# A change to a kernel

A Trainium2 kernel in raw Bass. Each change is traced through the code before it is run; then its result is given, and at the end why.

## The inputs

The reference program's inputs, by name, type and shape:

~~~text
x: float32 [8, 512, 512]
ctx_768: float32 [8, 120, 384]
mask_BxS2_bk0: bool [8, 120]
g_xattn: float32 [2]
g_ffn: float32 [2]
L0_xattn_ln_x_g: float32 [384]
L0_xattn_ln_x_b: float32 [384]
L0_xattn_ln_l_g: float32 [512]
L0_xattn_ln_l_b: float32 [512]
L0_xattn_qn_g: float32 [64]
L0_xattn_kn_g: float32 [64]
L0_xattn_Wq: float32 [512, 512]
L0_xattn_Wkv: float32 [1024, 384]
L0_xattn_Wlkv: float32 [1024, 512]
L0_xattn_Wo: float32 [512, 512]
L0_xattn_bo: float32 [512]
L0_ffn_scores: float32 [2048, 8]
L0_ffn_expert_weights: float32 [2048, 2]
L0_ffn_expert_indices: int32 [2048, 2]
L0_ffn_w1: float32 [8, 512, 2048]
L0_ffn_w2: float32 [8, 2048, 512]
L0_ffn_bias: float32 [512]
L1_xattn_wq: float32 [512, 512]
L1_xattn_bq: float32 [512]
L1_xattn_wk: float32 [384, 512]
L1_xattn_bk: float32 [512]
L1_xattn_wv: float32 [384, 512]
L1_xattn_bv: float32 [512]
L1_xattn_wo: float32 [512, 512]
L1_xattn_bo: float32 [512]
L1_ffn_gate_w: float32 [8, 512]
L1_ffn_w1: float32 [8, 512, 1024]
L1_ffn_w2: float32 [8, 1024, 512]
L1_ffn_w3: float32 [8, 512, 1024]
~~~

## The kernel

This version passes the check below. Parts that the changes do not touch are left out, as marked.

~~~python
from contextlib import ExitStack
import concourse.bass as bass
from concourse import mybir
F32 = mybir.dt.float32
F32R = mybir.dt.float32r
BF16 = mybir.dt.bfloat16
I32 = mybir.dt.int32
U8 = mybir.dt.uint8
ALU = mybir.AluOpType
ACT = mybir.ActivationFunctionType
AX = mybir.AxisListType
P = 128
D = 512
DC = D // P
B, S = 8, 512
QT = S // P
NTOK = B * S
CL, CD = 120, 384
CC = CD // P
KEYS = S + CL
EPS = 1e-5
E = 8
ROWS = 256
TOK0 = 2048
NA0 = 2 * TOK0 // P
NA1 = 2 * NTOK // P
NT0 = 2 * TOK0 // ROWS + E - 1
NT1 = 2 * NTOK // ROWS + E - 1
FF0, FF1 = 2048, 1024
MASKED = -1e30
class Count:
    def __init__(self, ctx, nc, name, per, credit=0):
        self.sem = ctx.enter_context(nc.semaphore(name))
        self.per, self.credit = per, credit
    def have(self, b, j):
        return b * self.per + (j + 1 + self.credit)
    def back(self, b, j, depth):
        assert self.credit >= depth
        return b * self.per + (j + 1 + self.credit - depth)
def ds(a, n):
    return bass.ds(a, n)
class Semaphores:
    def __init__(self, nc):
        self.nc, self.all = nc, []
    def enter_context(self, made):
        self.all.append(made.__enter__())
        return self.all[-1]
# ... lines 48 to 50 left out
class Core:
    pass
def setup(nc, k, ins):
    with ExitStack() as ctx:
# ... lines 55 to 63 stand in the diff
                pool.memset(k.halfneg[:, :], -0.5)
                pool.iota(k.iota_e[:, :], [[1, E]], base=0, channel_multiplier=0,
                          allow_small_or_imprecise_dtypes=True)
                pool.iota(k.iota_p[:, :], [[1, P]], base=0, channel_multiplier=0,
                          allow_small_or_imprecise_dtypes=True)
                pool.iota(k.tokcol[:, :], [[P, B * QT]], base=0, channel_multiplier=1,
                          allow_small_or_imprecise_dtypes=True)
                pool.wait_ge(zeroed, 2)
                pool.affine_select(out=k.ident[:, :], in_=k.ident[:, :], compare_op=ALU.not_equal, fill=1.0,
                                   base=0, pattern=[[-1, P]], channel_multiplier=1).then_inc(masks, 1)
                pool.affine_select(out=k.tri[:, :], in_=k.tri[:, :], compare_op=ALU.is_gt, fill=0.0,
                                   base=0, pattern=[[1, P]], channel_multiplier=-1).then_inc(masks, 1)
                pool.wait_ge(masks, 2)
            @block.sync
# ... lines 78 to 83 stand in the diff
                act.activation(k.gate[:, :], graw[:, :], ACT.Tanh).then_inc(tanhed, 1)
                act.wait_ge(tanhed, 1)
H0 = 8
DH0 = D // H0
# ... lines 88 to 98 left out
def attention0(nc, k, ins):
    sems = Semaphores(nc)
    with ExitStack() as ctx:
        sb = lambda n, s, d=F32: ctx.enter_context(nc.sbuf_tensor("a0_" + n, s, d))
        sem = lambda n: sems.enter_context(nc.semaphore("a0_" + n))
# ... lines 104 to 108 left out
        X, XC = sb("X", [P, QT, D]), sb("XC", [P, CD])
# ... lines 110 to 118 left out
        OT, R = sb("OT", [P, 2, DC, S]), sb("R", [P, QT, D])
# ... lines 120 to 125 left out
        x_in = [sem(f"x_in{t}") for t in range(QT + 1)]
        r_in = [sem(f"r_in{t}") for t in range(QT)]
        r_stored = [sem(f"r_stored{t}") for t in range(QT)]
        bn_step, stat, veps_step, rst, y_ready = sem("bn_step"), sem("stat"), sem("veps_step"), sem("rst"), sem("y_ready")
# ... lines 130 to 138 left out
        def there(b, f):
            kind, i = f
# ... lines 141 to 158 left out
        with nc.Block() as block:
            @block.sync
            def _(sp):
# ... lines 162 to 194 left out
            def _(pool):
                def root(n, t):
                    rows, i = rows_of(t), 5 * n + t
                    grow, plus = (1.0, EPS) if t == QT else (1.0 + EPS, EPS * EPS)
                    pool.wait_ge(stat, i + 1)
                    pool.nop(nofuse=True)
                    pool.tensor_scalar(veps[0:rows, t:t + 1], mv[0:rows, t, 1:2], grow, plus, ALU.mult, ALU.add).then_inc(veps_step, 1)
                    pool.wait_ge(veps_step, i + 1)
                    pool.tensor_tensor(rstd[0:rows, t:t + 1], veps[0:rows, t:t + 1], k.halfneg[0:rows, 0:1],
                                       ALU.pow).then_inc(rst, 1)
# ... lines 205 to 234 left out
            def _(pe):
# ... lines 236 to 265 left out
                def do(b, f):
                    kind, t = f
# ... lines 268 to 330 left out
            def _(act):
# ... lines 332 to 346 left out
                def empty(b, f):
                    kind, t = f
# ... lines 349 to 401 left out
            def _(dve):
# ... lines 403 to 413 left out
                def top(b, s, r):
# ... lines 415 to 418 left out
                def share(b, s, r):
# ... lines 420 to 438 left out
                def scale(b, t):
# ... lines 440 to 464 left out
                for b in bodies:
                    for s in range(STEPS):
# ... lines 467 to 481 left out
                            for t in NORM_AT.get(s, ()):
                                norm(b + 2, t)
                        for f in FILLS[s]:
# ... lines 485 to 491 stand in the diff
        sem = lambda n: k.sems.enter_context(nc.semaphore(name + n))
        tot, inc, off = sb("tot", [P, E, na]), sb("inc", [P, E, na]), sb("off", [P, E, na])
        cnt, cnt_i = sb("cnt", [P, E]), sb("cnt_i", [P, E], I32)
        tiles, tinc, base = sb("tiles", [P, E]), sb("tinc", [P, E]), sb("base", [P, E])
        slot, lo_i, hi_i = sb("slot", [P, na]), sb("lo_i", [P, na], I32), sb("hi_i", [P, na], I32)
        lo, hi = sb("lo", [P, na]), sb("hi", [P, na])
        iota_h, te = sb("iota_h", [P, nh]), sb("te", [P, nt])
# ... lines 499 to 504 stand in the diff
        built, used, inverted = sem("built"), sem("used"), sem("inverted")
        with nc.Block() as block:
            @block.gpsimd
            def _(pool):
                pool.iota(iota_h[:, :], [[1, nh]], base=0, channel_multiplier=0,
                          allow_small_or_imprecise_dtypes=True).then_inc(made, 1)
                pool.memset(one_na[:, :], 1.0).then_inc(made, 1)
                pool.wait_ge(made, 2)
            @block.tensor
            def _(pe):
                flat = onehot.rearrange("p e a -> p (e a)")
                nc.tensor.matmul(pre_b, k.tri[:, :], flat, start=True, stop=True)
                nc.tensor.matmul(tot_b, k.ones[:, :], flat, start=True, stop=True).then_inc(counted, 1)
                def invert(a, first, last, n0):
                    for q in range(RING):
                        pe.wait_ge(built, n0 + q + 1)
                        nc.tensor.matmul(inv_b, oh_lo[:, q, :], oh_hi[:, q, :], start=(first and q == 0),
                                         stop=(last and q == RING - 1), skip_group_check=True).then_inc(used, 1)
                invert(0, True, False, 0)
                with pe.Fori(1, na // RING - 1) as g:
                    invert(g, False, False, g * RING)
                invert(0, False, True, na - RING)
            @block.vector
            def _(dve):
                n = [0]
                def then(ins):
                    n[0] += 1
                    ins.then_inc(step, 1)
                    dve.wait_ge(step, n[0])
                dve.wait_ge(made, 2)
                dve.wait_ge(counted, 1)
                then(dve.tensor_copy(tot[:, :, :], tot_b.rearrange("p (e a) -> p e a", e=E)))
                for e in range(E):
                    then(dve.tensor_tensor_scan(inc[:, e, :], one_na[:, :], tot[:, e, :], 0.0, ALU.mult, ALU.add))
                then(dve.tensor_scalar(cnt_i[:, :], inc[:, :, na - 1], float(ROWS - 1), None, ALU.add))
                then(dve.tensor_scalar(cnt_i[:, :], cnt_i[:, :], ROWS.bit_length() - 1, None, ALU.logical_shift_right))
                then(dve.tensor_copy(tiles[:, :], cnt_i[:, :]))
# ... lines 542 to 552 left out
                then(dve.tensor_copy(lo[:, :], lo_i[:, :]))
                then(dve.tensor_copy(hi[:, :], hi_i[:, :]))
                then(dve.tensor_scalar(te[:, :], iota_h[:, 0:nt], tinc[:, 0:1], None, ALU.is_ge))
                for e in range(1, E):
# ... lines 557 to 566 stand in the diff
                with dve.Fori(1, na2 // RING) as g:
                    for q in range(RING):
                        dve.wait_ge(used, (g - 1) * RING + q + 1)
                        pair(g * RING + q, g * RING + q, q)
                with dve.Fori(0, na2 // RING) as g:
                    for q in range(RING):
# ... lines 573 to 579 stand in the diff
        sem = lambda n: k.sems.enter_context(nc.semaphore("rg_" + n))
        ei, ef, oh = sb("ei", [P, NA0], I32), sb("ef", [P, NA0]), sb("oh", [P, E, NA0])
        ew, loaded, step = sb("ew", [P, NA0]), sem("loaded"), sem("step")
        with nc.Block() as block:
            @block.sync
            def _(sp):
                sp.dma_start(ei[:, :], ins["ei"]).then_inc(loaded, 16)
                sp.dma_start(ew[:, :], ins["ew"]).then_inc(loaded, 16)
            @block.vector
            def _(dve):
                dve.wait_ge(loaded, 32)
                dve.tensor_copy(ef[:, :], ei[:, :]).then_inc(step, 1)
                dve.wait_ge(step, 1)
                dve.tensor_tensor(oh[:, :, :], ef[:, :].unsqueeze(1).to_broadcast([P, E, NA0]),
                                  k.iota_e[:, :].unsqueeze(2).to_broadcast([P, E, NA0]), ALU.is_equal).then_inc(step, 1)
                dve.tensor_scalar(k.w0[:, :], ew[:, :], k.gate[:, 2:3], None, ALU.mult).then_inc(step, 1)
                dve.wait_ge(step, 3)
        route(nc, k, "r0_", oh[:, :, :], NA0, NT0, k.slot0[:, :], k.idx0[:, :], k.te0[:, :])
def route_top2(nc, k):
    NT = B * QT
    with ExitStack() as ctx:
        sb = lambda n, s, d=F32: ctx.enter_context(nc.sbuf_tensor("rt_" + n, s, d))
        sem = lambda n: k.sems.enter_context(nc.semaphore("rt_" + n))
        pr, m, r = sb("pr", [P, NT, E]), sb("m", [P, NT]), sb("r", [P, NT])
# ... lines 604 to 610 stand in the diff
            def _(act):
                act.wait_ge(centred, 1)
                act.activation(pr[:, :, :], pr[:, :, :], ACT.Exp).then_inc(expd, 1)
            @block.vector
            def _(dve):
                n = [0]
                def then(ins):
                    n[0] += 1
                    ins.then_inc(step, 1)
                    dve.wait_ge(step, n[0])
                then(dve.tensor_reduce(m[:, :], k.logits[:, :, :], AX.X, ALU.max))
                dve.tensor_tensor(pr[:, :, :], k.logits[:, :, :], wide(m[:, :]), ALU.subtract).then_inc(centred, 1)
                then(dve.tensor_scalar(rank[:, :], k.iota_e[:, :], -1.0, float(E), ALU.mult, ALU.add))
                dve.wait_ge(expd, 1)
# ... lines 625 to 630 stand in the diff
                    rk = rank[:, :].unsqueeze(1).to_broadcast([P, NT, E])
                    then(dve.tensor_reduce(t, pr[:, :, :], AX.X, ALU.max))
                    then(dve.tensor_tensor(cand[:, :, :], pr[:, :, :], wide(t), ALU.is_equal))
                    then(dve.tensor_tensor(cand[:, :, :], cand[:, :, :], rk, ALU.mult))
                    then(dve.tensor_reduce(c1[:, :], cand[:, :, :], AX.X, ALU.max))
                    then(dve.tensor_tensor(cand[:, :, :], rk, wide(c1[:, :]), ALU.is_equal))
# ... lines 637 to 644 stand in the diff
    SLOTS = 8
    UP = 4
    DOWN = FC // 4
    PIECES = UP + DOWN
    PIECE = 4 * D
    gated = w_gate is not None
    fpp = ff // UP
    assert SLOTS * (1 if gated else 2) == FC and PIECES % 2 == 0
    with ExitStack() as ctx:
        sb = lambda n, s, d=F32: ctx.enter_context(nc.sbuf_tensor(name + n, s, d))
        sem = lambda n: k.sems.enter_context(nc.semaphore(name + n))
        count = lambda n, per, credit=0: Count(k.sems, nc, name + n, per, credit)
        raw = sb("raw", [P, 2, PIECE])
        WH, WL = sb("WH", [P, PIECES, PIECE], F32R), sb("WL", [P, PIECES, PIECE], F32R)
        X, Yo = sb("X", [P, MT, D]), sb("Yo", [P, MT, D])
        xh, xl = sb("xh", [P, DC, ROWS], F32R), sb("xl", [P, DC, ROWS], F32R)
# ... lines 661 to 667 stand in the diff
        up = [k.bank[:, n, :] for n in (0, 1, 4, 5)]
        warm = sb("warm", [P, 2])
        down = [k.bank[:, 2, :], k.bank[:, 3, :]]
        trb = [k.bank[:, 6, :], k.bank[:, 7, :]]
# ... lines 672 to 678 stand in the diff
        xh_step, xT_ready = count("xh_step", MT), count("xT_ready", MT, MT)
        up_done, act_done = count("up_done", SLOTS), count("act_done", SLOTS, 0 if gated else RING)
        warmed = sem("warmed")
        hf_ready, hh_step, h_ready = count("hf_ready", SLOTS, RING), count("hh_step", SLOTS), count("h_ready", SLOTS, 2)
        high_ready, w_ready = count("high_ready", PIECES), count("w_ready", PIECES, 2)
        down_done, y_ready = count("down_done", DOWN), count("y_ready", MT, MT)
# ... lines 685 to 691 left out
        with nc.Block() as block:
            @block.sync
            def _(sp):
                def load(j):
                    e = sp.value_load(te_i[0:1, ds(j, 1)], min_val=0, max_val=E - 1)
                    for p in range(PIECES):
                        sp.wait_ge(w_ready.sem, w_ready.back(j, p, 2))
                        sp.nop(nofuse=True)
                        if p < UP:
                            for g, w in enumerate((w_up, w_gate) if gated else (w_up,)):
                                sp.dma_start(cols(raw, p % 2)[:, g, :, :],
                                             w[ds(e, 1), :, fpp * p:fpp * p + fpp].rearrange("o (c p) n -> p (o c) n", p=P))\
                                    .then_inc(raw_in[p % 2], 16)
                        else:
                            q = p - UP
                            sp.dma_start(raw[:, p % 2, :].rearrange("p (c n) -> p c n", n=D),
                                         w_down[ds(e, 1), 4 * P * q:4 * P * (q + 1), :].rearrange("o (c p) n -> p (o c) n", p=P))\
                                .then_inc(raw_in[p % 2], 16)
                with sp.Fori(0, nt) as j:
# ... lines 711 to 717 stand in the diff
                    pool.nop(nofuse=True)
# ... lines 719 to 731 stand in the diff
                def turn(j):
                    for m in range(MT):
                        pe.wait_ge(x_ready.sem, x_ready.have(j, m))
                        pe.wait_ge(xT_ready.sem, xT_ready.back(j, m, MT))
# ... lines 736 to 739 left out
                def body(j, more):
                    pe.wait_ge(xT_ready.sem, xT_ready.have(j, MT - 1))
                    for n in range(SLOTS):
                        pc = n // 2
                        if n % 2 == 0:
                            pe.wait_ge(w_ready.sem, w_ready.have(j, pc))
                        pe.wait_ge(bank_read.sem, bank_read.back(j, n, RING))
# ... lines 747 to 756 left out
                    pe.wait_ge(y_ready.sem, y_ready.back(j, MT - 1, MT))
                    for pc in range(UP, PIECES):
                        pe.wait_ge(w_ready.sem, w_ready.have(j, pc))
                        for q in range(4):
                            f = 4 * (pc - UP) + q
                            n, o = (f, 0) if gated else (f // 2, f % 2 * ROWS)
                            pe.wait_ge(h_ready.sem, h_ready.have(j, n))
# ... lines 764 to 768 left out
                                                          stop=(f == FC - 1 and i == 2))
                        mm.then_inc(down_done.sem, 1)
                tiles(pe, body)
# ... lines 772 to 779 stand in the diff
                        if p < UP:
                            act.wait_ge(up_done.sem, up_done.have(j, 2 * p + 1) - SLOTS)
                        else:
                            act.wait_ge(down_done.sem, down_done.have(j, p - UP) - DOWN)
# ... lines 784 to 786 left out
                    act.activation(WH[:, p, :], raw[:, s, :], ACT.Copy).then_inc(high_ready.sem, 1)
# ... lines 788 to 790 left out
                def body(j, more):
                    act.activation(warm[:, 1:2], warm[:, 0:1], ACT.Silu if gated else ACT.Gelu)
                    for n in range(SLOTS):
                        act.wait_ge(up_done.sem, up_done.have(j, n))
                        used = hf_ready if gated else h_ready
                        act.wait_ge(used.sem, used.back(j, n, 2))
                        if gated:
                            act.activation(sil[:, n % 2, :], up[n % RING][:, 0:ROWS], ACT.Silu).then_inc(act_done.sem, 1)
                        else:
                            act.activation(hf[:, n % 2, :], up[n % RING], ACT.Gelu).then_inc(act_done.sem, 1)
                        if more and n % 2 == 1:
                            split(j + 1, n // 2)
# ... lines 803 to 808 stand in the diff
                        act.activation(Yo[:, m, :], down[m], ACT.Copy).then_inc(y_ready.sem, 1)
                    act.wait_ge(y_ready.sem, y_ready.have(j, MT - 1))
# ... lines 811 to 817 stand in the diff
                    dve.sem_inc(c.sem, c.credit)
                dve.memset(warm[:, :], 0.0).then_inc(warmed, 1)
                def split(j, p):
                    dve.wait_ge(high_ready.sem, high_ready.have(j, p))
                    dve.tensor_tensor(WL[:, p, :], raw[:, p % 2, :], WH[:, p, :].bitcast(F32), ALU.subtract)\
                        .then_inc(w_ready.sem, 1)
                def norm(j):
# ... lines 825 to 830 stand in the diff
                        dve.bn_aggr(mv[:, m, :], bst[:, m, :]).then_inc(stat.sem, 1)
                def scale(j):
                    dve.wait_ge(rst.sem, rst.have(j, 0))
                    for m in range(MT):
                        dve.tensor_scalar(X[:, m, :], X[:, m, :], mv[:, m, 0:1], rstd[:, m:m + 1],
                                          ALU.subtract, ALU.mult).then_inc(x_ready.sem, 1)
                def columns(j):
                    for m in range(MT):
                        c = slice(m * P, m * P + P)
                        dve.wait_ge(x_read.sem, x_read.have(j, m))
                        dve.tensor_copy(xh[:, :, c], trb[m].rearrange("p (c n) -> p c n", c=DC)).then_inc(xh_step.sem, 1)
                        dve.wait_ge(xh_step.sem, xh_step.have(j, m))
                        dve.tensor_tensor(xl[:, :, c], trb[m].rearrange("p (c n) -> p c n", c=DC), xh[:, :, c].bitcast(F32),
                                          ALU.subtract).then_inc(xT_ready.sem, 1)
                norm(0)
                scale(0)
                columns(0)
# ... lines 848 to 853 stand in the diff
                            dve.wait_ge(h_ready.sem, h_ready.back(j, n, 2))
                            dve.tensor_tensor(hf[:, n % 2, :], up[n % RING][:, ROWS:2 * ROWS], sil[:, n % 2, :], ALU.mult)\
                                .then_inc(hf_ready.sem, 1)
                            dve.wait_ge(hf_ready.sem, hf_ready.have(j, n))
                        dve.tensor_copy(hh[:, n, :], hf[:, n % 2, :]).then_inc(hh_step.sem, 1)
                        dve.wait_ge(hh_step.sem, hh_step.have(j, n))
# ... lines 860 to 876 left out
ORDER = (4, 5, 6, 7, 0, 1, 2, 3)
PLAIN = 4
# ... lines 879 to 890 left out
def attention1(nc, k, ins):
    sems = Semaphores(nc)
    with ExitStack() as ctx:
        sb = lambda n, s, d=F32: ctx.enter_context(nc.sbuf_tensor("a1_" + n, s, d))
        sem = lambda n: sems.enter_context(nc.semaphore("a1_" + n))
# ... lines 896 to 900 left out
        X, Y, G = sb("X", [P, 4, QT, D]), sb("Y", [P, QT, D]), sb("G", [P, 2, 2, D])
# ... lines 902 to 919 left out
        x_in = [[sem(f"x_in{r}{t}") for t in range(QT)] for r in range(2)]
        x3_stored = [sem(f"x3_stored{t}") for t in range(QT)]
        g_in = [[sem(f"g_in{s}{c}") for c in range(2)] for s in range(2)]
        x_biased, half_summed, x2_ready = sem("x_biased"), sem("half_summed"), sem("x2_ready")
        bn_step, stat, veps_step, rst, y_ready = sem("bn_step"), sem("stat"), sem("veps_step"), sem("rst"), sem("y_ready")
# ... lines 925 to 928 left out
        s_done, max_done, centred, exp_done = sem("s_done"), sem("max_done"), sem("centred"), sem("exp_done")
# ... lines 930 to 948 left out
        first_row = lambda i, t: ORDER[i] * S + t * P
        softmax = lambda n: 0 <= n < B
        with nc.Block() as block:
            @block.sync
            def _(sp):
                def load_x(i):
                    for t in range(QT):
                        if i >= 2:
# ... lines 957 to 963 stand in the diff
                for dst, src in ((wk, "wk1"), (ctxT, "ctxT"), (wv, "wv1")):
                    sp.dma_start(dst, ins[src].rearrange("(c p) n -> p c n", p=P)).then_inc(kv_in, 16)
                sp.dma_start(bk[:, :], ins["bk1"]).then_inc(kv_in, 16)
                sp.dma_start(bv[:, :], ins["bv1"][None, :].to_broadcast([P, D])).then_inc(kv_in, 16)
                sp.dma_start(bf[:, :], ins["bf0"][None, :].to_broadcast([P, D])).then_inc(kv_in, 16)
                load_x(0)
                for dst, src in ((wq, "wq1"), (wo, "wo1"), (gw, "gw1")):
                    sp.dma_start(dst[:, :, :], ins[src].rearrange("(c p) n -> p c n", p=P)).then_inc(w_in, 16)
                sp.dma_start(bq[:, :], ins["bq1"]).then_inc(w_in, 16)
                sp.dma_start(bo[:, :], ins["bo1"][None, :].to_broadcast([P, D])).then_inc(w_in, 16)
                for n in bodies:
                    if -1 <= n < B - 2:
                        load_x(n + 2)
# ... lines 977 to 986 stand in the diff
                pool.wait_ge(kv_in, 16 * 6)
                pool.tensor_scalar(bf[:, :], bf[:, :], k.gate[:, 2:3], None, ALU.mult).then_inc(folded, 1)
                pool.wait_ge(folded, 1)
                def bias(i, t):
                    pool.wait_ge(x_in[i % 2][t], 16 * (i // 2 + 1))
                    pool.tensor_tensor(X[:, i % 4, t, :], X[:, i % 4, t, :], bf[:, :], ALU.add).then_inc(x_biased, 1)
                    if comb(i):
# ... lines 994 to 997 left out
                        col = ORDER[i] * QT + t
# ... lines 999 to 1002 left out
                def root(i, t):
                    a = QT * i + t + 1
                    pool.wait_ge(stat, a)
                    pool.nop(nofuse=True)
                    pool.tensor_scalar(veps[:, t:t + 1], mv[:, t, 1:2], EPS, None, ALU.add).then_inc(veps_step, 1)
                    pool.wait_ge(veps_step, a)
                    pool.tensor_tensor(rstd[:, t:t + 1], veps[:, t:t + 1], k.halfneg[:, 0:1], ALU.pow).then_inc(rst, 1)
# ... lines 1010 to 1019 left out
                def share(u):
# ... lines 1021 to 1042 left out
            def _(pe):
                pe.wait_ge(kv_in, 16 * 6)
                for j in range(2 * DC):
                    m, part = j // 2, j % 2
# ... lines 1047 to 1087 left out
                def do(n, f):
                    kind, a = f
                    i = batch_of(n, f)
                    bk_, c_ = fill(i, f)
# ... lines 1092 to 1139 left out
            def _(act):
                act.wait_ge(kv_in, 16 * 6)
                for j in range(2 * DC):
                    m, part = j // 2, j % 2
# ... lines 1144 to 1164 left out
                def empty(n, f):
                    kind, a = f
# ... lines 1167 to 1169 left out
                    bk_, c_ = fill(i, f)
# ... lines 1171 to 1197 left out
            def _(dve):
                def add(i, t):
                    x = X[:, i % 4, t, :]
                    dve.wait_ge(x_biased, QT * i + t + 1)
                    if comb(i):
                        a, g, col = QT * (i - PLAIN) + t, t % 2, ORDER[i] * QT + t
# ... lines 1204 to 1235 left out
                def result(n, f):
                    t, i = f[1], batch_of(n, f)
                    bk_, c_ = fill(i, f)
# ... lines 1239 to 1255 left out
                def logits(n, f):
                    t, i = f[1], batch_of(n, f)
                    bk_, c_ = fill(i, f)
# ... lines 1259 to 1265 left out
                for n in bodies:
                    if n == -1:
                        keep_values()
                    for s in range(STEPS1):
# ... lines 1270 to 1281 left out
                        for f in FILLS1[s]:
                            if f[0] == "o" and there(n, f):
                                result(n, f)
# ... lines 1285 to 1336 stand in the diff
def build(nc, ins, out):
    k = Core()
    with ExitStack() as ctx:
        k.sems = ctx
        sb = lambda n, s, d=F32: ctx.enter_context(nc.sbuf_tensor(n, s, d))
        k.ident, k.tri, k.ones = sb("ident", [P, P]), sb("tri", [P, P]), sb("ones", [P, P])
        k.halfneg, k.gate = sb("halfneg", [P, 16]), sb("gate", [P, 4])
        k.iota_e, k.iota_p, k.tokcol = sb("iota_e", [P, E]), sb("iota_p", [P, P]), sb("tokcol", [P, B * QT])
        k.bank = ctx.enter_context(nc.psum_tensor("bank", [P, 8, 512], F32))
# ... lines 1346 to 1364 stand in the diff
    from concourse.bass_utils import run_bass_kernel_spmd
    columns = lambda v: v.reshape(-1, P).T
    assigned = lambda v: v.reshape(-1, P, 2).transpose(1, 2, 0).reshape(P, -1)
# ... lines 1368 to 1382 left out
    nc = bacc.Bacc("TRN2", target_bir_lowering=False, num_devices=1)
    arrays, ins = {}, {}
    for name in INS:
# ... lines 1386 to 1392 stand in the diff
~~~

## The check

Each version is built for the chip and then run in the instruction-level simulator with its race detector on. The run must end, and the outputs must be finite and agree with the reference within bounds. A version can fail by a data race, a semaphore race, a deadlock, NaN or inf, wrong values, a read of memory that it has not written, or a refusal by the build. The simulator fills memory that was never written with NaN and refuses most reads of bytes that still belong to an earlier tile.

## Change 1, to the kernel above

~~~diff
--- before.py
+++ after.py
@@ -55,9 +55,11 @@
         sem = lambda n: k.sems.enter_context(nc.semaphore(n))
         zeroed, masks, loaded, tanhed = sem("zeroed"), sem("masks"), sem("setup_loaded"), sem("tanhed")
         graw = ctx.enter_context(nc.sbuf_tensor("graw", [P, 4], F32))
+        spare, blank, spared = ctx.enter_context(nc.sbuf_tensor("spare", [P, D], F32)), sem("blank"), sem("spared")
         with nc.Block() as block:
             @block.gpsimd
             def _(pool):
+                pool.memset(spare[:, :], 0.0).then_inc(blank, 1)
                 pool.memset(k.ident[:, :], 0.0).then_inc(zeroed, 1)
                 pool.memset(k.tri[:, :], 1.0).then_inc(zeroed, 1)
                 pool.memset(k.ones[:, :], 1.0)
@@ -78,6 +80,11 @@
             def _(sp):
                 sp.dma_start(graw[:, 0:2], ins["g_xattn"][None, :].to_broadcast([P, 2])).then_inc(loaded, 16)
                 sp.dma_start(graw[:, 2:4], ins["g_ffn"][None, :].to_broadcast([P, 2])).then_inc(loaded, 16)
+                sp.wait_ge(blank, 1)
+                sp.dma_start(k.x3[NTOK:NTOK + P, :], spare[:, :]).then_inc(spared, 16)
+                sp.dma_start(k.out[NTOK:NTOK + P, :], spare[:, :]).then_inc(spared, 16)
+                sp.dma_start(k.share[NTOK:NTOK + P, :], spare[:, 0:E]).then_inc(spared, 16)
+                sp.wait_ge(spared, 48)
             @block.scalar
             def _(act):
                 act.wait_ge(loaded, 32)
@@ -485,7 +492,7 @@
                             if f[0] == "o" and there(b, f):
                                 result(b, f)
     sems.give_back()
-def route(nc, k, name, onehot, na, nt, slot_i, idx_i, te_i):
+def route(nc, k, name, onehot, na, nt, slot_i, idx_i, te_i, te_hot=None):
     nh = nt * ROWS // P
     with ExitStack() as ctx:
         sb = lambda n, s, d=F32: ctx.enter_context(nc.sbuf_tensor(name + n, s, d))
@@ -499,6 +506,7 @@
         RING = 4
         oh_lo, oh_hi = sb("oh_lo", [P, RING, P]), sb("oh_hi", [P, RING, nh])
         one_na = sb("one_na", [P, na])
+        tok, empty = (sb("tok", [P, B * QT]), sb("empty", [P, nh])) if te_hot is not None else (k.tokcol, None)
         pre_b, tot_b = k.bank[:, 0, 0:E * na], k.bank[:, 1, 0:E * na]
         inv_b = k.bank[:, 2, 0:nh]
         step, made, counted = sem("step"), sem("made"), sem("counted")
@@ -557,10 +565,14 @@
                     then(dve.scalar_tensor_tensor(te[:, :], iota_h[:, 0:nt], tinc[:, e:e + 1], te[:, :], ALU.is_ge, ALU.add))
                 then(dve.tensor_scalar(te[:, :], te[:, :], float(E - 1), None, ALU.min))
                 then(dve.tensor_copy(te_i, te[0:1, :]))
+                if te_hot is not None:
+                    then(dve.tensor_tensor(te_hot, te[:, :].unsqueeze(2).to_broadcast([P, nt, E]),
+                                           k.iota_e[:, :].unsqueeze(1).to_broadcast([P, nt, E]), ALU.is_equal))
+                    then(dve.tensor_scalar(tok[:, :], k.tokcol[:, :], float(NTOK), None, ALU.subtract))
                 na2 = na // 2
-                def pair(a, tok, q):
+                def pair(a, col, q):
                     dve.tensor_scalar(oh_lo[:, q, :], k.iota_p[:, :], lo[:, ds(a, 1)], None, ALU.is_equal)
-                    dve.tensor_scalar(oh_hi[:, q, :], iota_h[:, :], hi[:, ds(a, 1)], k.tokcol[:, ds(tok, 1)],
+                    dve.tensor_scalar(oh_hi[:, q, :], iota_h[:, :], hi[:, ds(a, 1)], tok[:, ds(col, 1)],
                                       ALU.is_equal, ALU.mult).then_inc(built, 1)
                 for q in range(RING):
                     pair(q, q, q)
@@ -573,7 +585,11 @@
                         dve.wait_ge(used, na2 - RING + g * RING + q + 1)
                         pair(na2 + g * RING + q, g * RING + q, q)
                 dve.wait_ge(used, na)
-                then(dve.tensor_copy(idx_i, inv_b))
+                if te_hot is None:
+                    then(dve.tensor_copy(idx_i, inv_b))
+                else:
+                    then(dve.tensor_scalar(empty[:, :], inv_b, 0.0, k.tokcol[:, 0:1], ALU.is_equal, ALU.mult))
+                    then(dve.scalar_tensor_tensor(idx_i, inv_b, float(NTOK), empty[:, :], ALU.add, ALU.add))
 def route_given(nc, k, ins):
     with ExitStack() as ctx:
         sb = lambda n, s, d=F32: ctx.enter_context(nc.sbuf_tensor("rg_" + n, s, d))
@@ -604,7 +620,8 @@
         rank, cand, c1, oh = sb("rank", [P, E]), sb("cand", [P, NT, E]), sb("c1", [P, NT]), sb("oh", [P, E, NA1])
         top = sb("top", [P, NA1])
         step, expd = sem("step"), sem("expd")
-        centred = sem("centred")
+        centred, shared, stored = sem("centred"), sem("shared"), sem("stored")
+        part = sb("part", [P, NT, E])
         wide = lambda v: v.unsqueeze(2).to_broadcast([P, NT, E])
         with nc.Block() as block:
             @block.scalar
@@ -625,6 +642,7 @@
                 then(dve.tensor_reduce(m[:, :], pr[:, :, :], AX.X, ALU.add))
                 then(dve.reciprocal(r[:, :], m[:, :]))
                 then(dve.tensor_tensor(pr[:, :, :], pr[:, :, :], wide(r[:, :]), ALU.mult))
+                dve.tensor_scalar(part[:, :, :], pr[:, :, :], k.gate[:, 3:4], None, ALU.mult).then_inc(shared, 1)
                 for c in range(2):
                     t = top[:, c * NT:c * NT + NT]
                     hot = oh[:, :, c * NT:c * NT + NT].rearrange("p e t -> p t e")
@@ -637,8 +655,12 @@
                     then(dve.tensor_copy(hot, cand[:, :, :]))
                     if c == 0:
                         then(dve.scalar_tensor_tensor(pr[:, :, :], cand[:, :, :], -2.0, pr[:, :, :], ALU.mult, ALU.add))
-                then(dve.tensor_scalar(k.w1[:, :], top[:, :], k.gate[:, 3:4], None, ALU.mult))
-        route(nc, k, "r1_", oh[:, :, :], NA1, NT1, k.slot1[:, :], k.idx1[:, :], k.te1[:, :])
+            @block.sync
+            def _(sp):
+                sp.wait_ge(shared, 1)
+                sp.dma_start(k.share[0:NTOK, :].rearrange("(t p) e -> p t e", p=P), part[:, :, :]).then_inc(stored, 16)
+                sp.wait_ge(stored, 16)
+        route(nc, k, "r1_", oh[:, :, :], NA1, NT1, k.slot1[:, :], k.idx1[:, :], k.te1[:, :], k.te1_hot[:, :, :])
 def experts(nc, k, name, src, w_up, w_gate, w_down, ff, nt, idx_i, te_i, dst):
     MT = ROWS // P
     FC = ff // P
@@ -661,7 +683,8 @@
         HW = ROWS if gated else 2 * ROWS
         hh, hl = sb("hh", [P, SLOTS, HW], F32R), sb("hl", [P, SLOTS, HW], F32R)
         hf, sil = sb("hf", [P, 2, HW]), (sb("sil", [P, 2, ROWS]) if gated else None)
-        icol = sb("icol", [P, MT], I32)
+        icol, ocol = sb("icol", [P, MT], I32), sb("ocol", [P, MT], I32)
+        prow, pick, wnext, wcol = sb("prow", [P, MT, E]), sb("pick", [P, MT, E]), sb("wnext", [P, MT]), sb("wcol", [P, MT])
         bst, mv = sb("bst", [P, MT, 6]), sb("mv", [P, MT, 2])
         veps, rstd = sb("veps", [P, MT]), sb("rstd", [P, MT])
         RING = 4
@@ -672,7 +695,9 @@
         raw_in, x_in, y_out = [sem(f"raw_in{s}") for s in range(2)], [sem(f"x_in{m}") for m in range(MT)], sem("y_out")
         raw_step = (16 if not gated else 32)
         raw_round = UP // 2 * raw_step + DOWN // 2 * 16
-        icopied = count("icopied", 1)
+        icopied, ocopied = count("icopied", 1), count("ocopied", 1)
+        landed = sem("landed")
+        p_in, picked, wnext_ready, wcol_ready = sem("p_in"), sem("picked"), sem("wnext_ready"), sem("wcol_ready")
         stepped, stat, rst = count("bn_step", MT), count("stat", MT), count("rstd_ready", 1)
         veps_step = count("veps_step", 1)
         x_ready, x_read = count("x_ready", MT), count("x_read", MT, MT)
@@ -711,7 +736,7 @@
                     load(j)
             @block.gpsimd
             def _(pool):
-                def gather(j):
+                def fetch(j):
                     pool.wait_ge(x_read.sem, x_read.back(j, MT - 1, MT))
                     pool.tensor_copy(icol[:, :], idx_i[:, ds(j * MT, MT)]).then_inc(icopied.sem, 1)
                     pool.wait_ge(icopied.sem, icopied.have(j, 0))
@@ -719,13 +744,44 @@
                     for m in range(MT):
                         pool.indirect_dma_start(X[:, m, :], None, src, bass.IndirectOffsetOnAxis(icol[:, m:m + 1], 0))\
                             .then_inc(x_in[m], 16)
+                    if gated:
+                        for m in range(MT):
+                            pool.indirect_dma_start(prow[:, m, :], None, k.share, bass.IndirectOffsetOnAxis(icol[:, m:m + 1], 0))\
+                                .then_inc(p_in, 16)
+                def root(j):
                     pool.wait_ge(stat.sem, stat.have(j, MT - 1))
                     pool.nop(nofuse=True)
                     pool.tensor_scalar(veps[:, :], mv[:, :, 1], EPS, None, ALU.add).then_inc(veps_step.sem, 1)
                     pool.wait_ge(veps_step.sem, veps_step.have(j, 0))
                     pool.tensor_tensor(rstd[:, :], veps[:, :], k.halfneg[:, 0:MT], ALU.pow).then_inc(rst.sem, 1)
-                with pool.Fori(0, nt) as j:
-                    gather(j)
+                def scatter(j):
+                    pool.tensor_copy(ocol[:, :], idx_i[:, ds(j * MT, MT)]).then_inc(ocopied.sem, 1)
+                    pool.wait_ge(ocopied.sem, ocopied.have(j, 0))
+                    pool.nop(nofuse=True)
+                    pool.wait_ge(y_ready.sem, y_ready.have(j, MT - 1))
+                    pool.nop(nofuse=True)
+                    for m in range(MT):
+                        pool.indirect_dma_start(k.out, bass.IndirectOffsetOnAxis(ocol[:, m:m + 1], 0), Yo[:, m, :], None,
+                                                compute_op=ALU.add, oob_is_err=True).then_inc(y_out, 16)
+                    pool.wait_ge(y_out, j * 32 + 32)
+                    pool.nop(nofuse=True)
+                    pool.sem_inc(landed, 1)
+                if gated:
+                    pool.sem_inc(landed, 1)
+                    fetch(0)
+                    root(0)
+                    fetch(1)
+                    with pool.Fori(0, nt - 2) as j:
+                        root(j + 1)
+                        fetch(j + 2)
+                        scatter(j)
+                    root(nt - 1)
+                    scatter(nt - 2)
+                    scatter(nt - 1)
+                else:
+                    with pool.Fori(0, nt) as j:
+                        fetch(j)
+                        root(j)
             @block.tensor
             def _(pe):
                 pe.sem_inc(x_read.sem, x_read.credit)
@@ -772,8 +828,8 @@
             @block.scalar
             def _(act):
                 act.sem_inc(y_ready.sem, y_ready.credit)
-                act.sem_inc(y_out, 16)
                 if not gated:
+                    act.sem_inc(y_out, 16)
                     act.sem_inc(act_done.sem, act_done.credit)
                 def split(j, p, first=False):
                     if not first:
@@ -803,6 +859,15 @@
                     if more:
                         for p in range(UP, PIECES):
                             split(j + 1, p)
+                    if gated:
+                        act.wait_ge(landed, j + 1)
+                        act.nop(nofuse=True)
+                        act.wait_ge(wcol_ready, j + 1)
+                        act.nop(nofuse=True)
+                        act.wait_ge(down_done.sem, down_done.have(j, DOWN - 1))
+                        for m in range(MT):
+                            act.activation(Yo[:, m, :], down[m], ACT.Copy, scale=wcol[:, m:m + 1]).then_inc(y_ready.sem, 1)
+                        return
                     act.wait_ge(y_out, j * 16 + 16)
                     act.wait_ge(down_done.sem, down_done.have(j, DOWN - 1))
                     for m in range(MT):
@@ -811,7 +876,8 @@
                     act.dma_start(dst[ds(j * ROWS, ROWS), :].rearrange("(m p) n -> p m n", p=P), Yo[:, :, :])\
                         .then_inc(y_out, 16)
                 tiles(act, body)
-                act.wait_ge(y_out, 16 * (nt + 1))
+                if not gated:
+                    act.wait_ge(y_out, 16 * (nt + 1))
             @block.vector
             def _(dve):
                 for c in (xT_ready, h_ready, w_ready, hf_ready):
@@ -825,6 +891,12 @@
                     for m in range(MT):
                         dve.wait_ge(x_in[m], j * 16 + 16)
                         dve.bn_stats(bst[:, m, :], X[:, m, :]).then_inc(stepped.sem, 1)
+                    if gated:
+                        dve.wait_ge(p_in, j * 32 + 32)
+                        dve.tensor_tensor(pick[:, :, :], prow[:, :, :], k.te1_hot[:, ds(j, 1), :].to_broadcast([P, MT, E]), ALU.mult)\
+                            .then_inc(picked, 1)
+                        dve.wait_ge(picked, j + 1)
+                        dve.tensor_reduce(wnext[:, :], pick[:, :, :], AX.X, ALU.add).then_inc(wnext_ready, 1)
                     for m in range(MT):
                         dve.wait_ge(stepped.sem, stepped.have(j, m))
                         dve.nop(nofuse=True)
@@ -848,6 +920,11 @@
                 for p in range(PIECES):
                     split(0, p)
                 def body(j, more):
+                    if gated:
+                        dve.wait_ge(wnext_ready, j + 1)
+                        dve.wait_ge(y_ready.sem, y_ready.back(j, MT - 1, MT))
+                        dve.tensor_copy(wcol[:, :], wnext[:, :]).then_inc(wcol_ready, 1)
+                        dve.wait_ge(wcol_ready, j + 1)
                     for n in range(SLOTS):
                         dve.wait_ge(act_done.sem, act_done.have(j, n))
                         if gated:
@@ -957,7 +1034,7 @@
                             sp.wait_ge(x_biased, QT * (i - 2) + t + 1)
                             sp.nop(nofuse=True)
                         if i >= 4:
-                            sp.wait_ge(x3_stored[t], 16 * (i - 3))
+                            sp.wait_ge(x3_stored[t], 32 * (i - 3))
                             sp.nop(nofuse=True)
                             sp.wait_ge(n3_ready, QT * (i - 4) + t + 1)
                         sp.dma_start(X[:, i % 4, t, :], k.x1[first_row(i, t):first_row(i, t) + P, :]).then_inc(x_in[i % 2][t], 16)
@@ -977,10 +1054,11 @@
                     if 0 <= n - 1 < B:
                         for t in range(QT):
                             sp.wait_ge(x3_ready, QT * (n - 1) + t + 1)
-                            sp.dma_start(k.x3[first_row(n - 1, t):first_row(n - 1, t) + P, :], X[:, (n - 1) % 4, t, :])\
-                                .then_inc(x3_stored[t], 16)
+                            for dst in (k.x3, k.out):
+                                sp.dma_start(dst[first_row(n - 1, t):first_row(n - 1, t) + P, :], X[:, (n - 1) % 4, t, :])\
+                                    .then_inc(x3_stored[t], 16)
                 for t in range(QT):
-                    sp.wait_ge(x3_stored[t], 16 * B)
+                    sp.wait_ge(x3_stored[t], 32 * B)
             @block.gpsimd
             def _(pool):
                 pool.memset(kcur[:, :, :, :, :], 0.0).then_inc(kzeroed, 1)
@@ -1285,52 +1363,6 @@
                             if f[0] == "r" and there(n, f):
                                 logits(n, f)
     sems.give_back()
-def combine(nc, k, out):
-    RING = 8
-    NT = B * QT
-    with ExitStack() as ctx:
-        sb = lambda n, s, d=F32: ctx.enter_context(nc.sbuf_tensor("c_" + n, s, d))
-        sem = lambda n: k.sems.enter_context(nc.semaphore("c_" + n))
-        X, G = sb("X", [P, NT, D]), sb("G", [P, RING, 2, D])
-        x_in = [sem(f"x_in{q}") for q in range(4)]
-        g_in = [[sem(f"g_in{q}{c}") for c in range(2)] for q in range(RING)]
-        half, done, stored = sem("half"), sem("done"), sem("stored")
-        with nc.Block() as block:
-            @block.sync
-            def _(sp):
-                for q in range(4):
-                    r = NT // 4
-                    sp.dma_start(X[:, q * r:q * r + r, :], k.x3[q * r * P:(q + 1) * r * P, :].rearrange("(t p) n -> p t n", p=P))\
-                        .then_inc(x_in[q], 16)
-            @block.gpsimd
-            def _(pool):
-                for t in range(NT):
-                    if t >= RING:
-                        pool.wait_ge(done, t - RING + 1)
-                        pool.nop(nofuse=True)
-                    for c in range(2):
-                        pool.indirect_dma_start(G[:, t % RING, c, :], None, k.y1,
-                                                bass.IndirectOffsetOnAxis(k.slot1[:, c * NT + t:c * NT + t + 1], 0))\
-                            .then_inc(g_in[t % RING][c], 16)
-            @block.vector
-            def _(dve):
-                for t in range(NT):
-                    q = t % RING
-                    if t % (NT // 4) == 0:
-                        dve.wait_ge(x_in[t // (NT // 4)], 16)
-                    dve.wait_ge(g_in[q][0], 16 * (t // RING + 1))
-                    dve.scalar_tensor_tensor(X[:, t, :], G[:, q, 0, :], k.w1[:, t:t + 1], X[:, t, :], ALU.mult, ALU.add)\
-                        .then_inc(half, 1)
-                    dve.wait_ge(half, t + 1)
-                    dve.wait_ge(g_in[q][1], 16 * (t // RING + 1))
-                    dve.scalar_tensor_tensor(X[:, t, :], G[:, q, 1, :], k.w1[:, NT + t:NT + t + 1], X[:, t, :], ALU.mult, ALU.add)\
-                        .then_inc(done, 1)
-            @block.scalar
-            def _(act):
-                for t in range(NT):
-                    act.wait_ge(done, t + 1)
-                    act.dma_start(out[t * P:t * P + P, :], X[:, t, :]).then_inc(stored, 16)
-                act.wait_ge(stored, 16 * NT)
 INS = ["x", "ctx", "mask", "g_xattn", "g_ffn", "wqT", "wlkvT", "wkvT", "woT", "lng", "lnb", "lxg", "lxb",
        "qng", "kng", "bo0", "ei", "ew", "w1_0", "w2_0", "bf0", "wq1", "wk1", "wv1", "wo1", "bq1", "bk1", "bv1", "bo1",
        "gw1", "ctxT", "w1_1", "w2_1", "w3_1"]
@@ -1346,19 +1378,20 @@
         k.slot0, k.slot1 = sb("slot0", [P, NA0], I32), sb("slot1", [P, NA1], I32)
         k.idx0, k.idx1 = sb("idx0", [P, NT0 * ROWS // P], I32), sb("idx1", [P, NT1 * ROWS // P], I32)
         k.te0, k.te1 = sb("te0", [1, NT0], I32), sb("te1", [1, NT1], I32)
-        k.w0, k.w1 = sb("w0", [P, NA0]), sb("w1", [P, NA1])
+        k.w0, k.te1_hot = sb("w0", [P, NA0]), sb("te1_hot", [P, NT1, E])
         k.logits = sb("logits", [P, B * QT, E])
         dram = lambda n, rows: nc.dram_tensor(n, [rows, D], F32, kind="Internal").ap()
-        k.x1, k.x2, k.x3 = dram("x1", NTOK), dram("x2", NTOK), dram("x3", NTOK)
-        k.y0, k.y1 = dram("y0", NT0 * ROWS), dram("y1", NT1 * ROWS)
+        k.x1, k.x3 = dram("x1", NTOK), dram("x3", NTOK + P)
+        k.y0 = dram("y0", NT0 * ROWS)
+        k.share = nc.dram_tensor("share", [NTOK + P, E], F32, kind="Internal").ap()
+        k.out = out
         setup(nc, k, ins)
         attention0(nc, k, ins)
         route_given(nc, k, ins)
         experts(nc, k, "e0_", k.x1, ins["w1_0"], None, ins["w2_0"], FF0, NT0, k.idx0, k.te0, k.y0)
         attention1(nc, k, ins)
         route_top2(nc, k)
-        experts(nc, k, "e1_", k.x3, ins["w1_1"], ins["w3_1"], ins["w2_1"], FF1, NT1, k.idx1, k.te1, k.y1)
-        combine(nc, k, out)
+        experts(nc, k, "e1_", k.x3, ins["w1_1"], ins["w3_1"], ins["w2_1"], FF1, NT1, k.idx1, k.te1, None)
 def kernel(**inputs):
     import numpy as np
     import concourse.bacc as bacc
@@ -1386,7 +1419,7 @@
         v = np.ascontiguousarray(host[name])
         arrays["in_" + name] = v
         ins[name] = nc.dram_tensor("in_" + name, v.shape, mybir.dt.from_np(v.dtype), kind="ExternalInput").ap()
-    out = nc.dram_tensor("out_0", (NTOK, D), F32, kind="ExternalOutput").ap()
+    out = nc.dram_tensor("out_0", (NTOK + P, D), F32, kind="ExternalOutput").ap()
     build(nc, ins, out)
     r = run_bass_kernel_spmd(nc, [arrays], core_ids=[0])
-    return r.results[0]["out_0"].reshape(B, S, D)
+    return r.results[0]["out_0"][:NTOK].reshape(B, S, D)
~~~

### Trace

1. Hunks in diff order.
   - `setup`: `spare` [P, 512], `blank` and `spared`. Three DMAs zero rows 4096..4223 of `k.x3`, `k.out` and `k.share`.
   - `route`: `te_hot`, `tok`, `empty`. The one-hot weight becomes token-4096, and `idx_i` is formed in two operations.
   - `route_top2`: `part` goes to `k.share`; `k.w1` is gone.
   - `experts`: `ocol`, `prow`, `pick`, `wnext`, `wcol` and their semaphores. `gather` splits into `fetch`/`root`, and `scatter` accumulates into `k.out`. ACT scales by `wcol`, and DVE picks the weight.
   - `attention1`: each x3 tile is stored twice, with `x3_stored` thresholds at 32 per round.
   - `combine`, `k.x2`, `k.y1` and `k.w1` are removed; `out` has 4224 rows.

2. Setup. Are the spare rows written before use? `sp.wait_ge(blank, 1)` follows the memset, and `sp.wait_ge(spared, 48)` covers three DMAs of 16. `k.out` and `k.share` are assigned before `setup`. The spare rows are zeros.

3. Index values. For token 0, `tok` is -4096; for token 4095 it is -1. So a filled slot is never zero, and an empty slot sums to 0. `empty` is (inv_b == 0) times `k.tokcol[:, 0:1]`, which is p. A filled slot gives tok-4096+4096+0 = tok; an empty one gives 4096+p, at most 4223, in bounds. Each two-operand DVE instruction has one PSUM input, which the Trainium skill's PSUM page allows.

4. `te_hot`. `te` is used on all partitions; the totals come from the `k.ones` matmul, so every partition holds them. `te1_hot` [P, 39, 8] is written through `then` before `experts`. `pick` multiplies `prow` by row j, so the sum is the share of that tile's expert.

5. `part`. `pr` is normalized under `then`, and `part` is probability times gate. Does the later in-place change of `pr` spoil it? That write follows several waited DVE operations on a FIFO engine, so the read comes first. SP waits for `shared`, stores 4096 rows and waits for `stored`. Token t*128+p matches `tokcol`.

6. Pool order in the gated case, nt = 32+7 = 39.
   - Start: landed=1, fetch(0), root(0), fetch(1).
   - Loop j=0: root(1), fetch(2), scatter(0).
   - j=18: root(19), fetch(20), scatter(18).
   - j=36: root(37), fetch(38), scatter(36).
   - After it: root(38), scatter(37), scatter(38). Every index occurs once.

7. Can that hang? ACT body j waits `landed` ≥ j+1. Body 0 is met by the initial 1; body 1 needs 2, after scatter(0). scatter(0) waits y_ready 0*2+4=4, credit 2 plus two activations of body 0. Before it, fetch(2) needs `x_read` from turn(1), whose scale needs root(1), earlier on Pool. DVE body j waits y_ready 2j+2, the outputs of body j-1, whose `wcol_ready` DVE gave at the start of body j-1. The exact place of turn and norm in the bodies is left out; no cycle shows in the printed lines.

8. Buffer reuse. `prow` is rewritten by fetch(j+2) only after turn(j+1). That turn follows scale(j+1) on DVE, behind norm(j+1)'s wait for `picked` ≥ j+2. `icol` is safe by the same chain, since the `p_in` wait in norm(j+1) covers both gathers at 32(j+2). `wnext` is copied and waited on with `wcol_ready` at the head of body j, before a norm(j+1) in that body. `wcol` is replaced only after both activations that read it. `Yo` and `ocol` are held by `y_out` 32j+32, then `landed`.

9. `y_out`, gated: starts at 0, as the ACT credit is now only for the ungated case. Two DMAs of 16 per tile give 32, 64, up to 39*32=1248. No later DMA is issued before the wait, so each full count has one meaning.

10. `attention1`: a tile's two stores give 32. load_x(i) waits 32(i-3): i=4 needs 32, i=7 needs 128, and the end needs 256. The next store of that t is issued after the load on the same SP stream, so none of its increments can stand in.

11. Space, for the larger expert phase: WH+WL 131072, raw 16384, X+Yo 8192, xh+xl 8192, hh+hl 32768, hf 4096, together 200704 bytes. Constants with `te1_hot` come to about 5800, and small tiles to about 400 with padding. About 206900 against about 208 KiB leaves roughly 6000. Semaphores fall by the removed `combine` set overall, and no total is near 256, the count on the core, of which some are reserved.

12. The scatter pair. The loop issues, for m=0 and m=1, `pool.indirect_dma_start(k.out, ..., Yo[:, m, :], None, compute_op=ALU.add, ...)` with only a shared `y_out` wait after both. Do the two name disjoint rows? Real tokens do, since one tile serves one expert. Empty slots are 4096+p, and p depends on the partition only. In an empty tile, column 2j gives 4096..4223 and column 2j+1 gives 4096..4223 again.

13. Does an empty tile occur? 8192 assignments need 32 tiles plus at most one partial per expert, and 39 is the worst case. A tile with no rows, or with fewer than 128 rows, repeats spare rows: with r<128 filled, partitions r..127 are empty in both columns. With data-dependent counts this is to be expected in ordinary input; all 39 tiles being used without one is very unlikely.

14. Does anything order m=0 before m=1? There is no wait between them. The Trainium skill's DMA page says that two DMAs on one queue are not ordered, and that an accumulating DMA beside another access of the same bytes needs the earlier semaphore. Uniqueness inside one DMA, which p gives, does not cover this pair.

15. Does it harm numbers? Spare shares are zero, so the added value is 0 times a finite value, and rows from 4096 on are cut off by `[:NTOK]`. The values of the returned rows survive; the unordered overlap in DRAM remains. Successive tiles are separated by `y_out`.

16. Weighing. Counts, space, first writes and the expert weights close on the printed lines. What stays open is the overlap of the two accumulating scatters on the spare rows of `k.out`, met at the first mostly empty tile. A detector that holds same-queue DMAs ordered would let it through. The forecast is a data race in DRAM, with moderate confidence.

Verdict before the run: it fails with a data race (chance of passing: 39 in 100).

### Result

The version failed with a data race.

~~~text
RaceCondition: Single-core race (core 0)
READ(out_0) without proper synchronization with prior op WRITE(out_0) that updates e1_y_out to 240, but this READ only waited on e1_y_out >= 224 since its last clear or decrement (64 increments before that are not counted). Both are SDMA packets (numbered per (queue, engine) ring, over the whole run, in the order their producers registered them): prior is packet #132 on SWDGE queue 0 (qPoolDynamic) engine 0; current is packet #133 on SWDGE queue 0 (qPoolDynamic) engine 0: same ring (engine 0), but no packet from #132 up to (not including) #133 carries DMB, and a bit on the later packet itself  [cut]
Prior Instruction I-18663 :  PL DMACopy out=[dt.float32@out_0_set:[[512, 4224], [1, 512]]] in=[dt.float32@e1_Yo_set:[[1024, 128], [1, 512]], dt.int32@e1_ocol_set:[[2, 128], [1, 1]], R[Pool_last_index_18661]] queue=qPoolDynamic mode=Copy oob_is_err=True cce_op=AluOpType.add single_packet=False ant_dge_precooked=False  update:S[e1_y_out]+=16
Current Instruction I-18666 :  PL DMACopy out=[dt.float32@out_0_set:[[512, 4224], [1, 512]]] in=[dt.float32@e1_Yo_set+512:[[1024, 128], [1, 512]], dt.int32@e1_ocol_set+1:[[2, 128], [1, 1]], R[Pool_last_index_18664]] queue=qPoolDynamic mode=Copy oob_is_err=True cce_op=AluOpType.add single_packet=False ant_dge_precooked=False  update:S[e1_y_out]+=16
~~~

## Trying a fix

Steps 12 to 14 found it: 240 is 32*7+16, the first scatter of tile 7; the second, packet #133, waited only for 224, the end of tile 6. Packets #132 and #133 share spare rows. A wait between the scatters must order them, whatever the indices.

~~~diff
--- before.py
+++ after.py
@@ -764,6 +764,6 @@
                         pool.indirect_dma_start(k.out, bass.IndirectOffsetOnAxis(ocol[:, m:m + 1], 0), Yo[:, m, :], None,
                                                 compute_op=ALU.add, oob_is_err=True).then_inc(y_out, 16)
-                    pool.wait_ge(y_out, j * 32 + 32)
-                    pool.nop(nofuse=True)
+                        pool.wait_ge(y_out, j * 32 + (16 * m + 16))
+                        pool.nop(nofuse=True)
                     pool.sem_inc(landed, 1)
                 if gated:
~~~

Each scatter now completes before the next is issued: the waits are 32j+16 and 32j+32, each equal to all increments issued so far. The last one still precedes `landed` and the reuse of `Yo` and `ocol`. No buffer or semaphore is added, and the new wait depends only on a DMA already issued, so no cycle arises. What remains is a fault after tile 7 that the stop hid; the other chains recounted from printed lines close. Chance of passing: 88 in 100.

The patched version passed the check.

The pass confirms that the wait between the two scatters closes the race, and that no second fault stood behind it in this run; the patched version was not run on a chip. The patch cures the fault. It gives up the overlap of the two scatters, also in full tiles whose rows are disjoint. Another place is `empty` in `route`, with separate spare rows for the two columns; it needs twice the spare rows in `k.x3`, `k.share` and `k.out`.

## Why change 1 failed

The Trainium skill's DMA page decides it: an accumulate reads its destination and writes it later, so another access of those bytes must wait for its semaphore. Before the change each tile went to its own rows of `k.y1` in one plain store, and empty slots had rows of their own there too. On a chip an addition may be lost, but each adds zero share times a finite value to rows that `[:NTOK]` drops, so only the checker objects.

The trace in hindsight. The forecast was right, and steps 12 to 14 decided it. The result settles step 16's doubt for these two scatters: the second's read after the first's write was refused, though the two packets are on one ring. A clause of step 11 is false: the semaphores do not fall by the whole `combine` set. Against its 23 the change adds 16 (two in `setup`, two in `route_top2`, six in each of the two `experts` calls), a net fall of 7; "no total is near 256" rests partly on left-out lines. Recounted: 39 tiles, scatters 0..36 then 37 and 38; `y_out` ends at 1248, in the patched version too; the larger expert phase is 200704 bytes; `x3_stored` ends at 256. Step 7's deadlock check and step 8's `wnext` order rest partly on left-out lines, though the run of the patched version ended. Step 13's short tile is certain, whatever the input: 39 tiles have 9984 slots for 8192 assignments, so 1792 are empty; either a tile has no rows, or the last tiles of the eight experts hold the 1792, 224 each on average, and at least one has fewer than 128 rows. Step 15's harmless values agree with the code.

To carry over. When a gather is turned into accumulating scatters, check that the row indices, padding included, differ across every pair of scatters with no completion wait between them, not only within one scatter.
